# A change to a kernel

A Trainium2 kernel in raw Bass. Each change is traced through the code before it is run; then its result is given, and at the end why.

## The inputs

From the reference program:

~~~python
kernel_name = 'mk_xattn_seq_d2_seqx_r4_0e3ea5'
~~~

The reference program's inputs, by name, type and shape:

~~~text
x: float32 [8, 256, 512]
ctx_2048: float32 [8, 256, 512]
mask_1x1xSxS2_fc1: float32 [1, 1, 256, 256]
mask_Bx1xSxS2_ff1: float32 [8, 1, 256, 256]
L0_xattn_ln1_w: float32 [512]
L0_xattn_ln1_b: float32 [512]
L0_xattn_ln2_w: float32 [512]
L0_xattn_ln2_b: float32 [512]
L0_xattn_maa_x: float32 [512]
L0_xattn_maa_w: float32 [512]
L0_xattn_maa_k: float32 [512]
L0_xattn_maa_v: float32 [512]
L0_xattn_maa_r: float32 [512]
L0_xattn_maa_g: float32 [512]
L0_xattn_maa_w1: float32 [512, 160]
L0_xattn_maa_w2: float32 [5, 32, 512]
L0_xattn_time_decay: float32 [512]
L0_xattn_decay_w1: float32 [512, 64]
L0_xattn_decay_w2: float32 [64, 512]
L0_xattn_faaaa: float32 [32, 16, 1]
L0_xattn_Wr: float32 [512, 512]
L0_xattn_Wk: float32 [512, 512]
L0_xattn_Wv: float32 [512, 512]
L0_xattn_Wg: float32 [512, 512]
L0_xattn_Wo: float32 [512, 512]
L0_xattn_gn_w: float32 [512]
L0_xattn_gn_b: float32 [512]
L0_xattn_fmaa_k: float32 [512]
L0_xattn_fmaa_r: float32 [512]
L0_xattn_fWk: float32 [512, 512]
L0_xattn_fWr: float32 [512, 512]
L0_xattn_fWv: float32 [512, 512]
L1_xattn_ln1_s: float32 [512]
L1_xattn_ln1_b: float32 [512]
L1_xattn_w_qkv: float32 [512, 1536]
L1_xattn_b_qkv: float32 [1536]
L1_xattn_w_ao: float32 [512, 512]
L1_xattn_b_ao: float32 [512]
L1_xattn_ln2_s: float32 [512]
L1_xattn_ln2_b: float32 [512]
L1_xattn_w_q: float32 [512, 512]
L1_xattn_b_q: float32 [512]
L1_xattn_w_kv: float32 [512, 1024]
L1_xattn_b_kv: float32 [1024]
L1_xattn_w_co: float32 [512, 512]
L1_xattn_b_co: float32 [512]
L1_xattn_ln3_s: float32 [512]
L1_xattn_ln3_b: float32 [512]
L1_xattn_w1: float32 [512, 2048]
L1_xattn_b1: float32 [2048]
L1_xattn_w2: float32 [2048, 512]
L1_xattn_b2: float32 [512]
~~~

## The kernel

This version passes the check below. Parts that the changes do not touch are left out, as marked.

~~~python
from contextlib import ExitStack
import concourse.bass as bass
from concourse import mybir
F32 = mybir.dt.float32
F32R = mybir.dt.float32r
ALU = mybir.AluOpType
ACT = mybir.ActivationFunctionType
P = 128
B = 8
L = 256
C = 512
CT = C // P
TT = L // P
S = 16
# ... lines 15 to 20 left out
FF = 4 * C
# ... lines 22 to 32 left out
class Count:
    def __init__(self, sem, per, ahead=0):
        self.sem, self.per, self.ahead = sem, per, ahead
    def at(self, n, k):
        return (n + self.ahead) * self.per + k
    def all(self, n):
        return (n + self.ahead + 1) * self.per
# ... lines 40 to 48 left out
def grant(eng, counts):
    for c in counts:
        if c.ahead:
            eng.sem_inc(c.sem, c.ahead * c.per)
def credit(eng, counts):
    for c in counts:
        eng.sem_inc(c.sem, c.per)
class Shared:
    def __init__(self, ctx, nc):
        def sb(name, shape, dtype=F32):
            return ctx.enter_context(nc.sbuf_tensor(f"shared_{name}", shape, dtype))
        self.wide = [[sb(f"w{i}_{part}", [P, CT, C], F32R) for part in ("hi", "lo")] for i in range(4)]
        self.lnT = [sb(f"lnT_{part}", [P, CT, L], F32R) for part in ("hi", "lo")]
# ... lines 62 to 95 stand in the diff
                 passed, parts=1, slots=CT):
        sb = lambda tile, shape: ctx.enter_context(nc.sbuf_tensor(f"{name}_ln_{tile}", shape, F32))
        self.nc, self.x, self.x_loaded, self.passed = nc, x, x_loaded, passed
# ... lines 99 to 116 left out
    def vector_moments(self, dve, n, par, with_eps=True):
        dve.wait_ge(self.x_loaded.sem, self.x_loaded.all(n))
# ... lines 119 to 143 left out
    def scalar_normalise(self, act, n, par):
        act.wait_ge(self.offset_done.sem, self.offset_done.all(n))
        act.wait_ge(self.turned_done.sem, self.turned_done.all(n - 1))
        for t in range(TT):
            r = act.activation(self.normed[:, t, :], self.x[par][:, t, :], ACT.Identity,
                               bias=self.offset[:, t:t + 1], scale=self.rstd[:, t:t + 1])
# ... lines 150 to 167 left out
    def scalar_out(self, act, n, part=0, before=None, scale=None, shift=None):
# ... lines 169 to 173 left out
        for c in self.channels(part):
            r = act.activation(self.out(c), self.turned[:, c % self.slots, :], ACT.Identity,
                               bias=(self.shift if shift is None else shift)[:, c:c + 1],
# ... lines 177 to 187 stand in the diff
    def tile(self, i):
        return self.stage[i % self.STAGES][:, :].rearrange("p (c l) -> p c l", l=self.chunks[i][3])
    def sync_load(self, sp, i):
        if i >= self.STAGES:
            sp.wait_ge(self.done.sem, i + 1 - self.STAGES)
        sp.dma_start(self.tile(i), self.chunks[i][0]).then_inc(self.staged[i % self.STAGES].sem, 16)
    def scalar_hi(self, act, i):
        act.wait_ge(self.staged[i % self.STAGES].sem, 16 * (i // self.STAGES + 1))
        act.activation(self.chunks[i][1], self.tile(i), ACT.Copy).then_inc(self.hi_done.sem, 1)
# ... lines 197 to 200 left out
def split_product(pe, out, a, b, start, stop):
    pe.matmul(out, a[0], b[0], start=start, stop=False)
    pe.matmul(out, a[0], b[1], start=False, stop=False)
    return pe.matmul(out, a[1], b[0], start=False, stop=stop)
def time_mix(nc, held, x_in, x_out, first_state, v_rows, weights):
    with ExitStack() as ctx:
        def sb(name, shape):
            return ctx.enter_context(nc.sbuf_tensor(f"tm_{name}", shape, F32))
        sem = counter(held, nc, "tm")
# ... lines 210 to 253 left out
        bank = [ctx.enter_context(nc.psum_tensor(f"tm_ps{i}", [P, CT, L], F32)) for i in range(3)]
        ps_mix, ps_proj, ps_y = bank
        ps_turn = ctx.enter_context(nc.psum_tensor("tm_ps_turn", [P, 2, L], F32))
        wide = ctx.enter_context(nc.psum_tensor("tm_wide", [P, 2, L], F32))
        weights_in = sem("weights_in", 0)
        passed = sem("passed", 0)
        first_in = sem("first_in", 0)
        proj_in = sem("proj_in", 0)
        x_loaded = sem("x_loaded", 16)
# ... lines 263 to 329 left out
        def _(sp):
# ... lines 331 to 366 left out
            def start():
# ... lines 368 to 387 left out
                sp.sem_inc(v_stored.sem, v_stored.per)
                load_x(2, 0)
            def step(n, par, prev_batch=True, next_batch=True, third_next=True):
                load_unit(n, par, RING - 1)
                if next_batch:
                    load_s0(n + 1, 1 - par)
                load_unit(n, par, RING)
                if prev_batch:
                    load_residual(n - 1)
                load_unit(n, par, RING + 1)
                if third_next:
                    load_x(n + 3, 1 - par)
                for u in range(RING + 2, UNITS):
                    load_unit(n, par, u)
                if next_batch:
                    store_v(n + 1, 1 - par)
                    for u in range(RING - 1):
                        load_unit(n + 1, 1 - par, u)
            def finish(n):
# ... lines 407 to 419 stand in the diff
            dve.memset(half[:, :], -0.5).then_inc(consts_done.sem, 1)
            dve.memset(warm[:, :], 1.0).then_inc(warm_set.sem, 1)
# ... lines 422 to 425 left out
            dve.memset(wide[:, :, 0:1], 0.0).then_inc(consts_done.sem, 1)
# ... lines 427 to 430 left out
            def scale_weights():
                dve.wait_ge(first_in.sem, 16 * 5)
# ... lines 433 to 546 left out
            def step(n, par, prev_batch, next_batch, second_next):
                for u in range(UNITS):
# ... lines 549 to 583 left out
                    if u == 7 and next_batch:
                        now_part(n + 1, 1 - par, 1)
            def finish(n):
                norm_rstd(n)
# ... lines 588 to 594 stand in the diff
            def unit_kv(n, par, u):
                c, h = u // 2, u % 2
                buf = unit[u % RING]
                pool.wait_ge(unit_loaded[u % RING].sem, unit_loaded[u % RING].at(n, 16 * (u // RING + 1)))
                if u == 0:
                    pool.wait_ge(proj_out.sem, proj_out.at(n, K))
                    pool.wait_ge(s0_centred.sem, s0_centred.all(n))
                    pool.wait_ge(read_out.sem, read_out.at(n - 1, UNITS - 1))
                else:
                    pool.wait_ge(read_out.sem, read_out.at(n, u - 1))
                pool.tensor_tensor(buf[:, :, 1:L], buf[:, :, 1:L],
                                   kT[par][:, c, 1:L].unsqueeze(1).broadcast_to([P, UW, L - 1]), ALU.mult)\
                    .then_inc(kv_done.sem, 1)
                pool.tensor_copy(buf[:, :, 0:1], s0[par][:, c, h * UW:(h + 1) * UW].unsqueeze(2))\
                    .then_inc(s0_used.sem, 1)
            def step(n, par, prev_batch, next_batch, second_next):
                for u in range(1, UNITS):
# ... lines 612 to 618 stand in the diff
            act.wait_ge(consts_done.sem, 8)
            act.activation(unused[:, :], eps[:, :], ACT.Sqrt)
            act.wait_ge(first_in.sem, 16 * 5)
# ... lines 622 to 697 left out
            def norm_scale(n):
                act.wait_ge(y_normed.sem, y_normed.all(n))
                for c in range(CT):
                    r = act.activation(y_sb[:, c, :], y_sb[:, c, :], ACT.Identity,
                                       bias=vec["gn_b"][:, c:c + 1], scale=vec["gn_w"][:, c:c + 1])
# ... lines 703 to 759 left out
            def finish(n):
                y_square(n)
                norm_std(n)
                place_rstd(n)
# ... lines 764 to 770 stand in the diff
            def hidden(n, later):
                pe.wait_ge(ln.out_done.sem, ln.out_done.all(n))
                if later:
# ... lines 774 to 950 left out
            def finish(n):
# ... lines 952 to 957 left out
                    keep_warm(1)
# ... lines 959 to 965 stand in the diff
            return ctx.enter_context(nc.sbuf_tensor(f"cm_{name}", shape, dtype))
        def parts(name, shape):
            return [sb(f"{name}_{part}", shape, F32R) for part in ("hi", "lo")]
        sem = counter(held, nc, "cm")
        w = {f: parts(f"w{f}", [P, CT, C]) for f in "krv"}
        chunks = [(weights["fW" + f][:, c:c + 2, :], w[f][0][:, c:c + 2, :], w[f][1][:, c:c + 2, :], C)
# ... lines 972 to 990 left out
        ps_turn = shared.two_banks(6)
        ps_k = shared.two_banks(0)
# ... lines 993 to 999 stand in the diff
        res_loaded = sem("res_loaded", 16)
# ... lines 1001 to 1005 left out
        k_ps = sem("k_ps", 1, 1)
# ... lines 1007 to 1018 left out
        ln = LayerNorm(ctx, nc, "cm", sem, x, x_loaded, ps_turn,
                       lambda eng, n, _: eng.wait_ge(mixed_done["r"].sem, mixed_done["r"].all(n - 1)),
                       lambda c: xc[:, c, 1:L + 1],
                       lambda eng, n: eng.wait_ge(mixed_done["r"].sem, mixed_done["r"].all(n - 1)),
# ... lines 1023 to 1026 left out
        def _(sp):
            grant(sp, [x_stored])
            def load(n, par):
                sp.wait_ge(ln.stats_done.sem, ln.stats_done.all(n - 1))
                sp.sem_inc(passed.sem, 1)
                sp.wait_ge(ln.normed_done.sem, ln.normed_done.all(n - 2))
                sp.sem_inc(passed.sem, 1)
                rows = x_in[n, :, :] if n < B else x_out[0, :, :]
                sp.dma_start(x[par][:, :, :], rows.rearrange("(t p) c -> p t c", p=P)).then_inc(x_loaded.sem, 16)
# ... lines 1036 to 1040 left out
            def first():
                sp.dma_start(x[0][:, :, :], x_in[0, :, :].rearrange("(t p) c -> p t c", p=P))\
                  .then_inc(x_loaded.sem, 16)
                for tile, name in [(fixed, "fixed"), (vecs, "chan_vecs"), (prev, "prev0")]:
                    sp.dma_start(tile[:, :, :], weights[name]).then_inc(first_in.sem, 16)
                for i in range(6):
                    split.sync_load(sp, i)
                for i in range(2):
                    sp.dma_start(shared.att_vecs[i][:, :, :], weights[("sa_vecs", "ca_vecs")[i]]).then_inc(next_vecs_in.sem, 16)
# ... lines 1050 to 1095 left out
            def first():
                norm(0, 0)
                for i in range(2):
                    split.vector_lo(dve, i)
                mix(0)
                mixed_lo(0, "k", k_ps)
                mixed_lo(0, "r", r_ps)
                for i in range(2, 6):
                    split.vector_lo(dve, i)
# ... lines 1105 to 1152 left out
            def first():
                for i in range(2):
                    split.scalar_hi(act, i)
                ln.scalar_out(act, 0, before=(xc, prev))
                mixed_hi(0, "k", k_ps)
                mixed_hi(0, "r", r_ps)
                for i in range(2, 6):
                    split.scalar_hi(act, i)
# ... lines 1161 to 1179 left out
        def _(pe):
            grant(pe, [ln.turned_done, k_ps, r_ps, v_ps])
            pe.wait_ge(first_in.sem, 16 * 3)
            def back(n):
# ... lines 1184 to 1200 left out
                pe.wait_ge(split.done.sem, 6)
# ... lines 1202 to 1208 left out
            def next_projections():
                pe.wait_ge(split.done.sem, 6 + 4)
                pe.wait_ge(next_split.sem, 1)
                pe.wait_ge(relu_done.sem, relu_done.all(B - 1))
                for f, out in ((0, shared.bank(1)), (1, shared.bank(0))):
                    for m in range(2):
                        for c in range(CT):
                            split_product(pe, out[:, m, :], [a[:, c, m * P:(m + 1) * P] for a in shared.wide[f]],
                                          [a[:, c, :] for a in shared.lnT], c == 0, c == CT - 1)
            ln.tensor_turn(pe, 0)
# ... lines 1219 to 1237 stand in the diff
    name = "at"
    with ExitStack() as ctx:
        def sb(tile, shape, dtype=F32):
            return ctx.enter_context(nc.sbuf_tensor(f"{name}_{tile}", shape, dtype))
        def parts(tile, shape):
            return [sb(f"{tile}_{part}", shape, F32R) for part in ("hi", "lo")]
        sem = counter(held, nc, name)
        PAIRS = NH // 2
        GROUPS = NH // HC
        LIVE = 4
        TURNED = 8
        wq, wk, wv, wo = shared.wide
        next_chunks = [(weights[1][f][:, c:c + 2, :], w[0][:, c:c + 2, :], w[1][:, c:c + 2, :], C)
# ... lines 1251 to 1256 stand in the diff
        ln_b.append(shared.ff_vecs[:, 1, :])
        bo = [sb(f"bo{i}", [P, C]) for i in range(2)]
        ident = shared.fixed[:, 0, :]
# ... lines 1260 to 1262 left out
        lnT_parts = shared.lnT
        src = sb("src", [P, CT, L])
        src_parts = [lnT_parts, parts("src", [P, CT, L])]
        qT_parts = parts("qT", [P, CT, L])
        kT_parts = parts("kT", [P, CT, L])
# ... lines 1268 to 1279 left out
        res = sb("res", [P, TT, C])
        ps_dense, ps_score, ps_turn, ps_mixed = ([shared.bank(2 * k + i) for i in range(2)] for k in range(4))
# ... lines 1282 to 1288 stand in the diff
        src_loaded = sem("src_loaded", 16)
        mask_loaded = sem("mask_loaded", 16)
# ... lines 1291 to 1300 left out
        q_ps = sem("q_ps", 2)
        k_ps = sem("k_ps", 2)
        v_ps = sem("v_ps", 2, 1)
        q_hi_done = sem("q_hi_done", 2)
        k_hi_done = sem("k_hi_done", 2)
        q_split = sem("q_split", 2)
        k_split = sem("k_split", 2)
# ... lines 1308 to 1324 left out
        ln = LayerNorm(ctx, nc, name, sem, x, x_loaded, None, None, None, None,
                       None, None, ident, half, passed, parts=2)
# ... lines 1327 to 1329 left out
        def _(sp):
# ... lines 1331 to 1342 left out
            def load_source(n, par):
                b = n - B
                sp.wait_ge(src_split.sem, src_split.all(b - 1))
                sp.sem_inc(passed.sem, 1)
# ... lines 1347 to 1349 left out
                sp.sem_inc(passed.sem, 1)
                sp.wait_ge(low_done.sem, low_done.all(n - 2))
                sp.sem_inc(passed.sem, 1)
                load_mask(1, b, 1 - par)
            def load_residual(n, layer):
                sp.wait_ge(x_stored.sem, x_stored.all(n - 1))
                sp.sem_inc(passed.sem, 1)
                sp.dma_start(res[:, :, :], x_of[layer][n - layer * B, :, :].rearrange("(t p) c -> p t c", p=P))\
                  .then_inc(res_loaded.sem, 16)
            def store(n, layer):
                sp.wait_ge(x_added.sem, x_added.all(n))
                sp.sem_inc(passed.sem, 1)
                sp.dma_start(x_of[layer + 1][n - layer * B, :, :].rearrange("(t p) c -> p t c", p=P), res[:, :, :])\
                  .then_inc(x_stored.sem, 16)
            def start():
                credit(sp, [x_loaded])
                load_mask(0, 0, 0)
                load_x(1, 1, 0)
# ... lines 1368 to 1373 stand in the diff
                if ahead >= 1 and (layer if next_layer is None else next_layer) == 1:
                    load_source(n + 1, 1 - par)
                if ahead == 2:
                    load_x(n + 2, par, layer if second_layer is None else second_layer)
                if second_layer == 1:
# ... lines 1379 to 1385 stand in the diff
            def finish(n):
# ... lines 1387 to 1405 stand in the diff
        @block.vector
        def _(dve):
# ... lines 1408 to 1420 left out
            def lowest(n, par, layer, h):
                m = 1 - par if layer else 0
                dve.wait_ge(masked.sem, masked.at(n, h + 1))
                dve.sem_inc(passed.sem, 1)
# ... lines 1425 to 1437 left out
            def proj_low(n, hi_done, halves, bias, bank, part, done):
                dve.wait_ge(hi_done.sem, hi_done.at(n, part + 1))
                for i in range(2):
                    c = 2 * part + i
                    r = dve.scalar_tensor_tensor(halves[1][:, c, :], ps_dense[bank][:, i, :], bias[:, c:c + 1],
                                                 halves[0][:, c, :], ALU.add, ALU.subtract)
                r.then_inc(done.sem, 1)
            def invert_sums(n, par):
# ... lines 1446 to 1449 left out
                dve.tensor_copy(wide_inv[:, :, :].rearrange("p t (h d) -> p t h d", d=HD),
                                row_inv[:, :, :].unsqueeze(3).broadcast_to([P, TT, NH, HD])).then_inc(inv_wide.sem, 1)
# ... lines 1452 to 1469 left out
            def step(n, par, layer, first=False, prev_layer=None, next_layer=None, second=False, next_batch=True):
                prev_batch = not first
                before = layer if prev_layer is None else prev_layer
# ... lines 1473 to 1478 stand in the diff
                        for i in (2 * s - 8, 2 * s - 7):
                            resplit.vector_lo(dve, 8 * layer + i)
# ... lines 1481 to 1484 left out
                    if s == 1:
                        if prev_batch:
# ... lines 1487 to 1497 stand in the diff
                        for part in range(2):
                            ln_low(n + 1, part)
                    if s == 5:
                        if prev_batch:
# ... lines 1502 to 1512 stand in the diff
                invert_sums(n, n % 2)
                normalise(n)
# ... lines 1515 to 1521 stand in the diff
            def masks_of(i, slot):
                pool.wait_ge(mask_loaded.sem, mask_loaded.all(i))
                pool.sem_inc(passed.sem, 1)
# ... lines 1525 to 1527 left out
                pool.sem_inc(passed.sem, 1)
                pool.tensor_scalar(mask_add[slot][:, :, :], mask_add[slot][:, :, :], -10000.0, 10000.0, ALU.mult, ALU.add)\
                    .then_inc(mask_done.sem, 1)
            def add_bias(n, layer):
                pool.wait_ge(res_loaded.sem, res_loaded.all(n))
                pool.wait_ge(bo_in.sem, 32)
                pool.tensor_tensor(res[:, :, :], res[:, :, :],
                                   bo[layer][:, :].unsqueeze(1).broadcast_to([P, TT, C]), ALU.add).then_inc(biased.sem, 1)
# ... lines 1536 to 1538 left out
            def step(n, par, layer, first=False, prev_layer=None, next_layer=None, second=False, next_batch=True):
                if not first:
                    add_bias(n - 1, layer if prev_layer is None else prev_layer)
# ... lines 1542 to 1548 stand in the diff
            credit(act, [lnT_done, ln_hi_done])
            def proj_high(n, ready, halves, bias, bank, part, done):
                act.wait_ge(ready.sem, ready.at(n, part + 1))
                act.wait_ge(score_ps.sem, score_ps.at(n - 1, (part + 1) * PAIRS // 2))
                for i in range(2):
                    c = 2 * part + i
                    r = act.activation(halves[0][:, c, :], ps_dense[bank][:, i, :], ACT.Identity, bias=bias[:, c:c + 1])
                r.then_inc(done.sem, 1)
            def v_copy(n, par, t):
                act.wait_ge(v_ps.sem, v_ps.at(n, t + 1))
                act.wait_ge(mixed_ps.sem, mixed_ps.all(n - 2))
                act.activation(v[par][:, t, :], rows[t], ACT.Copy).then_inc(v_out.sem, 1)
            def ln_out(n, part, layer):
# ... lines 1562 to 1564 left out
                for i in range(2):
                    c = 2 * part + i
                    r = act.activation(lnT[:, c, :], ps_mixed[1][:, i, :], ACT.Identity,
                                       bias=ln_b[layer][:, c:c + 1], scale=ln_s[layer][:, c:c + 1])
# ... lines 1569 to 1581 left out
            def exps(n, par, h):
# ... lines 1583 to 1586 left out
                for t in range(TT):
                    r = act.activation(prob[h % LIVE][:, t, :], low[h % LIVE][:, t, :], ACT.Exp,
                                       bias=low_min[h % LIVE][:, t:t + 1], scale=-1.0,
# ... lines 1590 to 1599 left out
            def mixed_high(n, layer):
                act.wait_ge(mixed_done.sem, mixed_done.all(n))
                act.wait_ge(out_ps.sem, out_ps.all(n - 1))
                for c in range(CT):
                    r = act.activation(mixedT_parts[0][:, c, :], mixedT[:, c, :], ACT.Identity, bias=b_v[layer][:, c:c + 1])
                r.then_inc(mixed_hi_done.sem, 1)
# ... lines 1606 to 1612 stand in the diff
                    resplit.scalar_hi(act, i)
            def step(n, par, layer, first=False, prev_layer=None, next_layer=None, second=False, next_batch=True):
                prev_batch = not first
                before = layer if prev_layer is None else prev_layer
                later = layer if next_layer is None else next_layer
# ... lines 1618 to 1623 stand in the diff
                    elif prev_batch:
                        for h in (2 * s - 4, 2 * s - 3):
                            prob_copy(n - 1, NH + h)
                    if s in (4, 6):
# ... lines 1628 to 1654 stand in the diff
                        if s == 3:
                            next_weights(n, (8 * layer, 8 * layer + 1), q_ps)
                        if s == 4:
# ... lines 1658 to 1670 stand in the diff
            credit(pe, [ln.turned_done])
# ... lines 1672 to 1741 left out
            def dense(n, par, layer, later, s, prev_batch, next_batch):
# ... lines 1743 to 1759 left out
                if s == 5 and next_batch:
                    pe.wait_ge(v_out.sem, v_out.all(n))
                    pe.wait_ge(ln_split.sem, ln_split.all(n + 1))
                    if later > layer:
                        pe.wait_ge(resplit.done.sem, 2)
                    project(q_ps, wq, lnT_parts, 1, 0)
                if s == 6 and next_batch:
                    if prev_batch:
                        pe.wait_ge(x_added.sem, x_added.at(n - 1, 1))
                    else:
                        pe.wait_ge(k_split.sem, k_split.all(n))
                    if later:
                        pe.wait_ge(src_split.sem, src_split.all(n + 1 - B))
                    if later > layer:
                        pe.wait_ge(resplit.done.sem, 4)
                    project(k_ps, wk, src_parts[later], 0, 0)
                if s == 7 and prev_batch:
                    if next_batch:
                        pe.wait_ge(q_split.sem, q_split.at(n + 1, 1))
# ... lines 1779 to 1781 left out
            def start():
                pe.sem_inc(q_ps.sem, 1)
                pe.sem_inc(k_ps.sem, 1)
            def ff_hidden(g, tiles):
# ... lines 1786 to 1793 stand in the diff
                    pe.wait_ge(resplit.done.sem, 6)
                for s in range(PAIRS):
                    if second and s == 4:
                        pe.wait_ge(resplit.done.sem, 8)
# ... lines 1798 to 1811 left out
            def finish(n):
                turn(n, PAIRS - 1)
                pe.wait_ge(resplit.done.sem, 14)
# ... lines 1815 to 1825 left out
                by_rows(out_ps, mixedT_parts, wo, 0, 0)
# ... lines 1827 to 1833 stand in the diff
        def sb(name, shape, dtype=F32):
            return ctx.enter_context(nc.sbuf_tensor(f"ff_{name}", shape, dtype))
        sem = counter(held, nc, "ff")
        w1 = shared.wide
        w2 = [sb(f"w2_{part}", [P, FF // P, C], F32R) for part in ("hi", "lo")]
        w1_chunks = [(weights["w1"][:, c:c + 2, 3 * C:4 * C], w1[3][0][:, c:c + 2, :], w1[3][1][:, c:c + 2, :], C)
                     for c in (0, 2)]
        w2_chunks = [(weights["w2"][:, k:k + 2, :], w2[0][:, k:k + 2, :], w2[1][:, k:k + 2, :], C)
# ... lines 1842 to 1863 stand in the diff
        x_stored = sem("x_stored", 16, 2)
# ... lines 1865 to 1868 left out
        pre_done = sem("pre_done", GROUPS, 1)
# ... lines 1870 to 1878 left out
        ln = LayerNorm(ctx, nc, "ff", sem, x, x_loaded, ps_turn,
                       lambda eng, n, _: eng.wait_ge(ln_out().sem, ln_out().all(n - 1)),
                       lambda c: lnT[:, c, :],
                       lambda eng, n: eng.wait_ge(ln_done.sem, ln_done.all(n - 1)),
# ... lines 1883 to 1889 left out
        def _(sp):
            grant(sp, [x_stored])
            def load(n, par):
                sp.wait_ge(ln.stats_done.sem, ln.stats_done.all(n - 1))
                sp.sem_inc(passed.sem, 1)
                sp.wait_ge(x_stored.sem, x_stored.all(n - 2))
                sp.sem_inc(passed.sem, 1)
                sp.dma_start(x[par][:, :, :], x_in[n, :, :].rearrange("(t p) c -> p t c", p=P))\
                  .then_inc(x_loaded.sem, 16)
            def store(n, par):
                sp.wait_ge(x_added.sem, x_added.all(n))
                sp.sem_inc(passed.sem, 1)
# ... lines 1902 to 1921 stand in the diff
            grant(dve, [ln.stats_done, ln_done, gelu_done, hid_done, x_added])
# ... lines 1923 to 1931 left out
            def square(n, g):
                u, poly = pre[g % 2][:, :, :], gel[g % 2][:, :, :]
                dve.wait_ge(pre_done.sem, pre_done.at(n, g + 1))
# ... lines 1935 to 1954 left out
            def first():
                square(0, 0)
                for i in range(2):
                    split.vector_lo(dve, i)
# ... lines 1959 to 1982 left out
            def last(n, par):
                for g in range(1, GROUPS):
                    gelu(n, g - 1)
# ... lines 1986 to 1992 stand in the diff
            def cube(n, g):
                pool.wait_ge(poly_done.sem, poly_done.at(n, g + 1))
                pool.tensor_tensor(gel[g % 2][:, :, :], gel[g % 2][:, :, :], pre[g % 2][:, :, :], ALU.mult)\
                    .then_inc(cube_done.sem, 1)
            def front(n, par, first=False):
                if first:
                    pool.wait_ge(x_loaded.sem, x_loaded.all(0))
# ... lines 2000 to 2002 left out
                pool.wait_ge(b2_in.sem, 16)
                pool.tensor_tensor(x[par][:, :, :], x[par][:, :, :],
                                   b2[:, :].unsqueeze(1).broadcast_to([P, TT, C]), ALU.add).then_inc(biased.sem, 1)
            def first():
                credit(pool, [ln.rstd_done])
                cube(0, 0)
                front(0, 0, True)
            def step(n, par, first=False):
                cube(n, 1)
                cube(n, 2)
                front(n + 1, 1 - par)
                cube(n, 3)
                cube(n + 1, 0)
# ... lines 2016 to 2027 stand in the diff
                act.wait_ge(hid_ps.sem, hid_ps.all(n - 1))
                act.activation(lnT_parts[0][:, :, :], lnT[:, :, :], ACT.Copy).then_inc(ln_hi_done.sem, 1)
            def pre_copy(n, g):
                act.wait_ge(hid_ps.sem, hid_ps.at(n, g + 1))
                act.wait_ge(gelu_done.sem, gelu_done.at(n, g - 1))
                for c in range(CT):
                    r = act.activation(pre[g % 2][:, c, :], ps_hid[g % 2][:, c, :], ACT.Identity,
                                       bias=b1[:, g * CT + c:g * CT + c + 1])
                r.then_inc(pre_done.sem, 1)
            def tanhs(n, g):
                act.wait_ge(cube_done.sem, cube_done.at(n, g + 1))
# ... lines 2039 to 2051 stand in the diff
                ln_hi(n + 1)
                tanhs(n, GROUPS - 1)
                if first:
                    for i in (8, 9):
                        split.scalar_hi(act, i)
                pre_copy(n + 1, 0)
            def last(n, par):
                for g in range(1, GROUPS):
# ... lines 2060 to 2066 stand in the diff
            credit(pe, [ln.turned_done])
            def hidden(n, g):
                if g == 0:
                    pe.wait_ge(ln_done.sem, ln_done.all(n))
                pe.wait_ge(pre_done.sem, pre_done.at(n, g - 1))
# ... lines 2072 to 2086 left out
            def first():
                pe.sem_inc(hid_ps.sem, 2)
            def step(n, par, first=False):
# ... lines 2090 to 2092 left out
                if first:
                    pe.wait_ge(split.done.sem, 2)
                output(n, 0)
                if first:
                    pe.wait_ge(split.done.sem, 4)
                hidden(n, 3)
                if first:
                    pe.wait_ge(split.done.sem, 6)
                output(n, 1)
                ln.tensor_turn(pe, n + 1)
                if first:
                    pe.wait_ge(split.done.sem, 8)
                output(n, 2)
                hidden(n + 1, 0)
                if first:
                    pe.wait_ge(split.done.sem, 10)
                output(n, 3)
            def last(n, par):
                hidden(n, 1)
                hidden(n, 2)
                output(n, 0)
                hidden(n, 3)
# ... lines 2115 to 2121 stand in the diff
    ctx_rows = ins["ctx"]
    first_state = ctx_rows[:, 2:2 + S, :].rearrange("b s c -> b (s c)").rearrange("b (p s) -> b p s", s=S)
    time_mix(nc, held, ins["x"], xs[0], first_state, v_rows, ins)
    end_phase(nc, held)
    with ExitStack() as ctx:
        shared = Shared(ctx, nc)
        channel_mix(nc, held, xs[0], xs[1], ins, shared)
        end_phase(nc, held)
        ff_weights = {"vecs": ins["ff_vecs"], "w1": ins["w1"], "w2": ins["w2"], "b1": ins["b1"], "b2": ins["b2"]}
# ... lines 2131 to 2195 left out
def kernel(**inputs):
# ... lines 2197 to 2201 left out
    for name, a in layouts(inputs).items():
        arrays[f"in_{name}"] = a
        ins[name] = nc.dram_tensor(f"in_{name}", a.shape, mybir.dt.from_np(a.dtype), kind="ExternalInput").ap()
# ... lines 2205 to 2210 left out
~~~

## The check

Each version is built for the chip and then run in the instruction-level simulator with its race detector on. The run must end, and the outputs must be finite and agree with the reference within bounds. A version can fail by a data race, a semaphore race, a deadlock, NaN or inf, wrong values, a read of memory that it has not written, or a refusal by the build. The simulator fills memory that was never written with NaN and refuses most reads of bytes that still belong to an earlier tile.

## Change 1, to the kernel above

~~~diff
--- before.py
+++ after.py
@@ -62,34 +62,24 @@
         self.fixed = sb("fixed", [P, 2, P])
         self.att_vecs = [sb(f"att_vecs{i}", [P, 5, CT]) for i in range(2)]
         self.ff_vecs = sb("ff_vecs", [P, 2, CT])
+        self.ff_b1 = sb("ff_b1", [P, FF // P])
+        self.stage = [sb(f"stage{i}", [P, CT * L]) for i in range(4)]
+        self.ff_pre = [self.stage[2 + i][:, :].rearrange("p (c l) -> p c l", l=L) for i in range(2)]
         self.banks = ctx.enter_context(nc.psum_tensor("shared_banks", [P, 8, C], F32))
     def bank(self, i, l=L):
         return self.banks[:, i, :].rearrange("p (t l) -> p t l", l=l)
     def two_banks(self, i, l=L):
         return self.banks[:, i:i + 2, :].rearrange("p b (t l) -> p (b t) l", l=l)
-def over_batches(eng, first, step, last):
-    first()
-    with eng.Fori(0, B // 2 - 1) as i:
-        for par in range(2):
-            step(i * 2 + par, par)
-    step(B - 2, 0)
-    last(B - 1, 1)
-def over_first_and_batches(eng, first, step, last):
+def over_first_and_batches(first, step, last):
     first()
     step(0, 0, True)
-    with eng.Fori(0, B // 2 - 1) as i:
-        for par in (1, 0):
-            step(i * 2 + (2 - par), par)
+    for n in range(1, B - 1):
+        step(n, n % 2)
     last(B - 1, 1)
-def over_four_stages(eng, start, step, finish):
+def over_four_stages(start, step, finish):
     start()
-    step(0, 0, False, True, True)
-    with eng.Fori(0, B // 2 - 2) as i:
-        for par in (1, 0):
-            step(i * 2 + (2 - par), par, True, True, True)
-    step(B - 3, 1, True, True, True)
-    step(B - 2, 0, True, True, False)
-    step(B - 1, 1, True, False, False)
+    for n in range(B):
+        step(n, n % 2, n > 0, n < B - 1, n < B - 2)
     finish(B - 1)
 class LayerNorm:
     def __init__(self, ctx, nc, name, sem, x, x_loaded, turned, turned_free, out, out_free, scale, shift, ident, half,
@@ -177,11 +167,11 @@
                                scale=(self.scale if scale is None else scale)[:, c:c + 1])
         r.then_inc(self.out_done.sem, 1)
 class SplitWeights:
-    def __init__(self, ctx, nc, name, sem, chunks, stages=4):
+    def __init__(self, ctx, nc, name, sem, chunks, stages=4, shared=()):
         self.chunks = chunks
         self.STAGES = stages
-        self.stage = [ctx.enter_context(nc.sbuf_tensor(f"{name}_stage{i}", [P, CT * L], F32))
-                      for i in range(self.STAGES)]
+        self.stage = list(shared) + [ctx.enter_context(nc.sbuf_tensor(f"{name}_stage{i}", [P, CT * L], F32))
+                                     for i in range(stages - len(shared))]
         self.staged = [sem(f"{name}_staged{i}", 0) for i in range(self.STAGES)]
         self.hi_done = sem(f"{name}_w_hi_done", 0)
         self.done = sem(f"{name}_w_done", 0)
@@ -407,13 +397,8 @@
                 load_residual(n)
                 sp.wait_ge(x_stored.sem, x_stored.all(n))
             start()
-            step(0, 0, prev_batch=False)
-            with sp.Fori(0, B // 2 - 2) as i:
-                for par in (1, 0):
-                    step(i * 2 + (2 - par), par)
-            step(B - 3, 1, third_next=False)
-            step(B - 2, 0, third_next=False)
-            step(B - 1, 1, next_batch=False, third_next=False)
+            for n in range(B):
+                step(n, n % 2, n > 0, n < B - 1, n < B - 3)
             finish(B - 1)
         @block.vector
         def _(dve):
@@ -588,7 +573,7 @@
                 for i in range(2):
                     norm_apply(n, i)
                 gate(n, n % 2)
-            over_four_stages(dve, start, step, finish)
+            over_four_stages(start, step, finish)
         @block.gpsimd
         def _(pool):
             pool.wait_ge(consts_done.sem, 8)
@@ -612,7 +597,7 @@
                     unit_kv(n, par, u)
                 if next_batch:
                     unit_kv(n + 1, 1 - par, 0)
-            over_four_stages(pool, lambda: unit_kv(0, 0, 0), step, lambda n: None)
+            over_four_stages(lambda: unit_kv(0, 0, 0), step, lambda n: None)
         @block.scalar
         def _(act):
             grant(act, [proj_out, std_done, y_copied, wide_done, x_added, ln.normed_done])
@@ -764,7 +749,7 @@
                 norm_scale(n)
                 result_out(n)
                 store(n)
-            over_four_stages(act, start, step, finish)
+            over_four_stages(start, step, finish)
         @block.tensor
         def _(pe):
             grant(pe, [ln.turned_done, proj_ps, now_ps, now_read, unit_summed, mix_ps])
@@ -959,7 +944,7 @@
                 keep_warm(6)
                 for t in range(TT):
                     output(n, 0, t)
-            over_four_stages(pe, start, step, finish)
+            over_four_stages(start, step, finish)
 def channel_mix(nc, held, x_in, x_out, weights, shared):
     with ExitStack() as ctx:
         def sb(name, shape, dtype=F32):
@@ -993,7 +978,7 @@
         ps_r = shared.two_banks(2, C)
         ps_v = shared.two_banks(4, C)
         first_in = sem("first_in", 0)
-        split = SplitWeights(ctx, nc, "cm", sem, chunks)
+        split = SplitWeights(ctx, nc, "cm", sem, chunks, 4, shared.stage)
         passed = sem("passed", 0)
         consts_done = sem("consts_done", 0)
         x_loaded = sem("x_loaded", 16)
@@ -1219,19 +1204,16 @@
             for n in range(B):
                 back(n)
             next_projections()
-def over_two_layers(eng, start, step, finish):
+def over_two_layers(start, step, finish):
     start()
     step(0, 0, 0, first=True)
-    with eng.Fori(0, B // 2 - 1) as i:
-        for par in (1, 0):
-            step(i * 2 + (2 - par), par, 0)
+    for n in range(1, B - 1):
+        step(n, n % 2, 0)
     step(B - 1, 1, 0, next_layer=1)
     step(B, 0, 1, prev_layer=0)
     step(B + 1, 1, 1, prev_layer=1, second=True)
-    with eng.Fori(0, B // 2 - 2) as i:
-        for par in (0, 1):
-            step(i * 2 + (B + 2 + par), par, 1)
-    step(2 * B - 2, 0, 1)
+    for n in range(B + 2, 2 * B - 1):
+        step(n, n % 2, 1)
     step(2 * B - 1, 1, 1, next_layer=2, next_batch=False)
     finish(2 * B - 1)
 def attentions(nc, held, x_in, x_mid, x_out, source, masks_in, weights, ff_weights, shared):
@@ -1251,6 +1233,7 @@
                        for f, w in (("q", wq), ("k", wk), ("v", wv), ("o", wo)) for c in (0, 2)]
         next_chunks += [(ff_weights["w1"][:, c:c + 2, g * C:(g + 1) * C], w[0][:, c:c + 2, :], w[1][:, c:c + 2, :], C)
                         for g, w in enumerate((wq, wk, wv)) for c in (0, 2)]
+        next_chunks += [(ff_weights["w2"][:, k:k + 2, :], None, None, C) for k in (0, 2)]
         vecs = shared.att_vecs
         ln_s, ln_b, b_q, b_k, b_v = ([vecs[layer][:, i, :] for layer in range(2)] for i in range(5))
         ln_s.append(shared.ff_vecs[:, 0, :])
@@ -1282,7 +1265,8 @@
         rows = [p[:, :, :].rearrange("p t l -> p (t l)") for p in ps_dense]
         bo_in = sem("bo_in", 0)
         ff_vecs_in = sem("ff_vecs_in", 0)
-        resplit = SplitWeights(ctx, nc, "at_next", sem, next_chunks, 2)
+        ff_hidden_ps = sem("ff_hidden_ps", 0)
+        resplit = SplitWeights(ctx, nc, "at_next", sem, next_chunks, 2, shared.stage[:2])
         passed = sem("passed", 0)
         consts_done = sem("consts_done", 0)
         x_loaded = sem("x_loaded", 16)
@@ -1368,6 +1352,7 @@
                 for layer in range(2):
                     sp.dma_start(bo[layer][:, :], weights[layer]["bo"].unsqueeze(0).broadcast_to([P, C])).then_inc(bo_in.sem, 16)
                 sp.dma_start(shared.ff_vecs[:, :, :], ff_weights["vecs"]).then_inc(ff_vecs_in.sem, 16)
+                sp.dma_start(shared.ff_b1[:, :], ff_weights["b1"]).then_inc(ff_vecs_in.sem, 16)
             def step(n, par, layer, first=False, prev_layer=None, next_layer=None, second_layer=None, ahead=2):
                 if not first:
                     load_residual(n - 1, layer if prev_layer is None else prev_layer)
@@ -1379,7 +1364,7 @@
                     for i in range(0, 2) if next_layer is None else range(2, 8):
                         resplit.sync_load(sp, i)
                 if second_layer == 2:
-                    for i in range(8, 10) if next_layer is None else range(10, 14):
+                    for i in range(8, 10) if next_layer is None else range(10, 16):
                         resplit.sync_load(sp, i)
                 if not first:
                     store(n - 1, layer if prev_layer is None else prev_layer)
@@ -1387,19 +1372,17 @@
                 load_residual(n, 1)
                 store(n, 1)
                 sp.wait_ge(x_stored.sem, x_stored.all(n))
+                for staged in resplit.staged:
+                    sp.wait_ge(staged.sem, 16 * len(next_chunks) // 2)
             start()
             step(0, 0, 0, first=True)
-            with sp.Fori(0, B // 2 - 2) as i:
-                for par in (1, 0):
-                    step(i * 2 + (2 - par), par, 0)
-            step(B - 3, 1, 0)
+            for n in range(1, B - 2):
+                step(n, n % 2, 0)
             step(B - 2, 0, 0, second_layer=1)
             step(B - 1, 1, 0, next_layer=1, second_layer=1)
             step(B, 0, 1, prev_layer=0)
-            with sp.Fori(0, B // 2 - 2) as i:
-                for par in (1, 0):
-                    step(i * 2 + (B + 2 - par), par, 1)
-            step(2 * B - 3, 1, 1)
+            for n in range(B + 1, 2 * B - 2):
+                step(n, n % 2, 1)
             step(2 * B - 2, 0, 1, second_layer=2)
             step(2 * B - 1, 1, 1, next_layer=2, second_layer=2, ahead=0)
             finish(2 * B - 1)
@@ -1473,6 +1456,14 @@
                 later = layer if next_layer is None else next_layer
                 for s in range(PAIRS):
                     mask_scores(n, par, layer, s)
+                    if s == 2:
+                        proj_low(n, q_hi_done, qT_parts, b_q[layer], 1, 1, q_split)
+                    if s == 3:
+                        proj_low(n, k_hi_done, kT_parts, b_k[layer], 0, 1, k_split)
+                    if s == 6 and next_batch:
+                        proj_low(n + 1, q_hi_done, qT_parts, b_q[later], 1, 0, q_split)
+                    if s == 7 and next_batch:
+                        proj_low(n + 1, k_hi_done, kT_parts, b_k[later], 0, 0, k_split)
                     for h in (2 * s, 2 * s + 1):
                         lowest(n, par, layer, h)
                     if later > layer and 4 <= s < 7:
@@ -1487,11 +1478,9 @@
                             invert_sums(n - 1, 1 - par)
                         ln.vector_normalise(dve, n + 1, 1 - par)
                     if s == 2:
-                        proj_low(n, q_hi_done, qT_parts, b_q[layer], 1, 1, q_split)
                         if prev_batch:
                             normalise(n - 1)
                     if s == 3:
-                        proj_low(n, k_hi_done, kT_parts, b_k[layer], 0, 1, k_split)
                         if prev_batch:
                             mixed_low(n - 1, before)
                     if s == 4:
@@ -1502,11 +1491,7 @@
                             residual(n - 1, 0)
                         if later and next_batch:
                             src_low(n + 1)
-                    if s == 6 and next_batch:
-                        proj_low(n + 1, q_hi_done, qT_parts, b_q[later], 1, 0, q_split)
                     if s == 7:
-                        if next_batch:
-                            proj_low(n + 1, k_hi_done, kT_parts, b_k[later], 0, 0, k_split)
                         if prev_batch:
                             residual(n - 1, 1)
             def finish(n):
@@ -1515,7 +1500,7 @@
                 mixed_low(n, 1)
                 for t in range(TT):
                     residual(n, t)
-            over_two_layers(dve, start, step, finish)
+            over_two_layers(start, step, finish)
         @block.gpsimd
         def _(pool):
             pool.wait_ge(consts_done.sem, 1)
@@ -1542,7 +1527,7 @@
                 ln.gpsimd_rstd(pool, n + 1)
                 if next_batch and (layer if next_layer is None else next_layer):
                     masks_of(n + 2 - B, par)
-            over_two_layers(pool, start, step, lambda n: add_bias(n, 1))
+            over_two_layers(start, step, lambda n: add_bias(n, 1))
         @block.scalar
         def _(act):
             grant(act, [prob_done, probT_done, raw_done])
@@ -1606,7 +1591,7 @@
             def start():
                 proj_high(0, q_ps, qT_parts, b_q[0], 1, 0, q_hi_done)
                 proj_high(0, k_ps, kT_parts, b_k[0], 0, 0, k_hi_done)
-                act.wait_ge(ff_vecs_in.sem, 16)
+                act.wait_ge(ff_vecs_in.sem, 32)
             def next_weights(n, chunks, read):
                 act.wait_ge(read.sem, read.all(n))
                 for i in chunks:
@@ -1618,6 +1603,14 @@
                 for s in range(PAIRS):
                     if second and s == 1:
                         next_weights(n - 2, (6, 7), out_ps)
+                    if s == 2:
+                        proj_high(n, q_ps, qT_parts, b_q[layer], 1, 1, q_hi_done)
+                    if s == 3:
+                        proj_high(n, k_ps, kT_parts, b_k[layer], 0, 1, k_hi_done)
+                    if s == 6 and next_batch:
+                        proj_high(n + 1, q_ps, qT_parts, b_q[later], 1, 0, q_hi_done)
+                    if s == 7 and next_batch:
+                        proj_high(n + 1, k_ps, kT_parts, b_k[later], 0, 0, k_hi_done)
                     if s >= 2:
                         for h in (2 * s - 4, 2 * s - 3):
                             prob_copy(n, h)
@@ -1628,27 +1621,20 @@
                         raw_copy(n, s // 2 - 2)
                     if prev_batch and s in (0, 2):
                         raw_copy(n - 1, s // 2 + 2)
-                    if s == 2:
-                        proj_high(n, q_ps, qT_parts, b_q[layer], 1, 1, q_hi_done)
-                    if s == 3:
-                        proj_high(n, k_ps, kT_parts, b_k[layer], 0, 1, k_hi_done)
-                    if s == 6 and next_batch:
-                        proj_high(n + 1, q_ps, qT_parts, b_q[later], 1, 0, q_hi_done)
-                    if s == 7 and next_batch:
-                        proj_high(n + 1, k_ps, kT_parts, b_k[later], 0, 0, k_hi_done)
                     if s == 3 and prev_batch:
                         mixed_high(n - 1, before)
                     if s == 4:
                         ln_high(n + 1, 0, layer)
                         ln_out(n + 1, 1, later)
                         ln_high(n + 1, 1, layer)
+                    if s == 3:
+                        v_copy(n, par, 1)
                     for h in (2 * s, 2 * s + 1):
                         exps(n, par, h)
                     if s == 0:
                         v_copy(n, par, 0)
                     if s == 3:
                         ln_out(n + 1, 0, later)
-                        v_copy(n, par, 1)
                     if s == 5 and next_batch and later:
                         src_high(n + 1)
                     if later > layer:
@@ -1658,13 +1644,20 @@
                             next_weights(n, (8 * layer + 2, 8 * layer + 3), k_ps)
                         if s == 5:
                             next_weights(n, (8 * layer + 4, 8 * layer + 5), v_ps)
+            def ff_pre(g):
+                for c in range(CT):
+                    act.wait_ge(ff_hidden_ps.sem, CT * g + c // 2 * 2 + 2)
+                    act.activation(shared.ff_pre[g][:, c, :], shared.two_banks(2 + 2 * g)[:, c, :], ACT.Identity,
+                                   bias=shared.ff_b1[:, g * CT + c:g * CT + c + 1])
             def finish(n):
                 for h in range(NH - 4, NH):
                     prob_copy(n, h)
                 for g in (2, 3):
                     raw_copy(n, g)
                 mixed_high(n, 1)
-            over_two_layers(act, start, step, finish)
+                for g in range(2):
+                    ff_pre(g)
+            over_two_layers(start, step, finish)
         @block.tensor
         def _(pe):
             grant(pe, [ln.turned_done, v_ps, score_ps, prob_ps, mixed_ps, inv_ps, out_ps])
@@ -1786,8 +1779,9 @@
                 out = shared.two_banks(2 + 2 * g)
                 for m in tiles:
                     for c in range(CT):
-                        split_product(pe, out[:, m, :], [w[:, c, m * P:(m + 1) * P] for w in shared.wide[g]],
-                                      [a[:, c, :] for a in lnT_parts], c == 0, c == CT - 1)
+                        r = split_product(pe, out[:, m, :], [w[:, c, m * P:(m + 1) * P] for w in shared.wide[g]],
+                                          [a[:, c, :] for a in lnT_parts], c == 0, c == CT - 1)
+                    r.then_inc(ff_hidden_ps.sem, 1)
             def step(n, par, layer, first=False, prev_layer=None, next_layer=None, second=False, next_batch=True):
                 prev_batch = not first
                 if prev_layer == 0:
@@ -1827,7 +1821,7 @@
                 pe.wait_ge(x_added.sem, x_added.all(n - 1))
                 by_rows(out_ps, mixedT_parts, wo, 1, 1)
                 ff_hidden(1, (1, 2, 3))
-            over_two_layers(pe, start, step, finish)
+            over_two_layers(start, step, finish)
 def mlp(nc, held, x_in, x_out, weights, shared):
     GROUPS = FF // C
     with ExitStack() as ctx:
@@ -1842,22 +1836,21 @@
                      for k in range(0, FF // P, 2)]
         chunks = w2_chunks[:2] + w1_chunks + w2_chunks[2:]
         vecs = shared.ff_vecs
-        b1 = sb("b1", [P, FF // P])
+        b1 = shared.ff_b1
         b2 = sb("b2", [P, C])
         fixed = shared.fixed
         half = sb("half", [P, TT])
         x = [sb(f"x{i}", [P, TT, C]) for i in range(2)]
         lnT = sb("lnT", [P, CT, L])
         lnT_parts = shared.lnT
-        pre = [sb(f"pre{i}", [P, CT, L]) for i in range(2)]
+        pre = shared.ff_pre
         gel = [sb(f"gel{i}", [P, CT, L]) for i in range(2)]
         hid = [[sb(f"hid_{part}{i}", [P, CT, L], F32R) for i in range(2)] for part in ("hi", "lo")]
         ps_turn = shared.two_banks(6)
         ps_hid = [shared.two_banks(2), shared.two_banks(4)]
         ps_out = shared.two_banks(0, C)
-        first_in = sem("first_in", 0)
         b2_in = sem("b2_in", 0)
-        split = SplitWeights(ctx, nc, "ff", sem, chunks)
+        split = SplitWeights(ctx, nc, "ff", sem, chunks, 4, shared.stage[:2])
         passed = sem("passed", 0)
         consts_done = sem("consts_done", 0)
         x_loaded = sem("x_loaded", 16)
@@ -1902,20 +1895,26 @@
                 sp.dma_start(x_out[n, :, :].rearrange("(t p) c -> p t c", p=P), x[par][:, :, :])\
                   .then_inc(x_stored.sem, 16)
             def first():
-                sp.dma_start(b1[:, :], weights["b1"]).then_inc(first_in.sem, 16)
+                for staged in split.staged[:2]:
+                    sp.sem_inc(staged.sem, 16)
+                for i in (2, 3):
+                    split.sync_load(sp, i)
                 sp.dma_start(x[0][:, :, :], x_in[0, :, :].rearrange("(t p) c -> p t c", p=P))\
                   .then_inc(x_loaded.sem, 16)
-                for i in range(len(chunks)):
+                sp.dma_start(b2[:, :], weights["b2"].unsqueeze(0).broadcast_to([P, C])).then_inc(b2_in.sem, 16)
+                sp.wait_ge(x_loaded.sem, x_loaded.all(0))
+                sp.sem_inc(passed.sem, 1)
+                load(1, 1)
+                for i in range(4, len(chunks)):
                     split.sync_load(sp, i)
-                    if i == 1:
-                        sp.dma_start(b2[:, :], weights["b2"].unsqueeze(0).broadcast_to([P, C])).then_inc(b2_in.sem, 16)
             def step(n, par, first=False):
-                load(n + 1, 1 - par)
+                if not first:
+                    load(n + 1, 1 - par)
                 store(n, par)
             def last(n, par):
                 store(n, par)
                 sp.wait_ge(x_stored.sem, x_stored.all(n))
-            over_first_and_batches(sp, first, step, last)
+            over_first_and_batches(first, step, last)
         @block.vector
         def _(dve):
             dve.memset(half[:, :], -0.5).then_inc(consts_done.sem, 1)
@@ -1986,7 +1985,7 @@
                     square(n, g)
                 gelu(n, GROUPS - 1)
                 back(n, par)
-            over_first_and_batches(dve, first, step, last)
+            over_first_and_batches(first, step, last)
         @block.gpsimd
         def _(pool):
             pool.wait_ge(consts_done.sem, 1)
@@ -2016,12 +2015,11 @@
             def last(n, par):
                 for g in range(1, GROUPS):
                     cube(n, g)
-            over_first_and_batches(pool, first, step, last)
+            over_first_and_batches(first, step, last)
         @block.scalar
         def _(act):
             grant(act, [ln.out_done, pre_done])
             credit(act, [ln.out_done, ln_hi_done])
-            act.wait_ge(first_in.sem, 16)
             def ln_hi(n):
                 ln.scalar_out(act, n)
                 act.wait_ge(ln.out_done.sem, ln.out_done.all(n))
@@ -2039,13 +2037,14 @@
                 act.activation(gel[g % 2][:, :, :], gel[g % 2][:, :, :], ACT.Tanh, scale=0.7978845608028654)\
                    .then_inc(tanh_done.sem, 1)
             def first():
-                pre_copy(0, 0)
+                act.sem_inc(pre_done.sem, 2)
                 for i in range(2):
                     split.scalar_hi(act, i)
             def step(n, par, first=False):
                 for g in range(1, GROUPS):
                     tanhs(n, g - 1)
-                    pre_copy(n, g)
+                    if not first or g > 1:
+                        pre_copy(n, g)
                     if first:
                         for i in (2 * g, 2 * g + 1):
                             split.scalar_hi(act, i)
@@ -2060,7 +2059,7 @@
                     tanhs(n, g - 1)
                     pre_copy(n, g)
                 tanhs(n, GROUPS - 1)
-            over_first_and_batches(act, first, step, last)
+            over_first_and_batches(first, step, last)
         @block.tensor
         def _(pe):
             grant(pe, [ln.turned_done, hid_ps, out_ps])
@@ -2115,7 +2114,7 @@
                 output(n, 1)
                 output(n, 2)
                 output(n, 3)
-            over_first_and_batches(pe, first, step, last)
+            over_first_and_batches(first, step, last)
 def build(nc, ins, out, scratch):
     held = []
     xs, v_rows = scratch
~~~

### Trace

1. The hunks in order.
 - Shared gains `ff_b1` (64 B per partition), four `stage` tiles (4 KiB each) and `ff_pre`, which views stage[2] and stage[3].
 - The `Fori` drivers become Python loops in time_mix, attentions and mlp. `over_batches` goes.
 - SplitWeights takes `shared` tiles. cm uses all four, at uses stage[:2], ff uses stage[:2] plus two of its own.
 - at: two w2 chunks (14, 15) and a `b1` load are added, `ff_vecs_in` is waited to 32, and sp waits for the staged semaphores at its end.
 - at: proj_low, proj_high and v_copy(1) move earlier.
 - at: `ff_pre` evacuates banks 2 to 5 under the new `ff_hidden_ps`.
 - ff: `first_in` goes, stages 0 and 1 are credited, load(1) moves into `first`, and pre_copy is skipped for groups 0 and 1 of batch 0.

2. Do the unrolled loops give the same trips? `over_first_and_batches`: the old i=0..2 with par (1,0) gives 1..6; the new range(1,7) gives 1..6 with par n%2. Four stages: the flag `n < B - 2` is true at 5 and false at 6 and 7, as before. time_mix sp: `n < B - 3` is true at 4 and false at 5, matching `step(B - 3, 1, third_next=False)`. Two layers: the old second loop gave 10..13 and then 14; range(10,15) gives the same. at sp: 1..4 then 5 becomes range(1,6), and 9..12 then 13 becomes range(9,14). All agree in parity as well. No printed call to `over_batches` remains.

3. Space. cm loses 16 KiB of its own and gains 16 KiB shared, plus 64 B. ff loses four stages and two `pre` (24 KiB) and holds 16 KiB shared plus 8 KiB own: level. at had 8 KiB of stages and now carries 16, so it grows by 8 KiB plus 64 B. Known there: wide 64, lnT 8, stage 16, src 4, three parts pairs 24, bo 4, res 4. Other allocations are left out, so the total cannot be formed. The Trainium skill's SBUF page gives about 208 KiB usable; the printed part is far under that.

4. Chunks 14 and 15. Could the extra loads overwrite stage data still being split, or block sp for ever? `sp.wait_ge(self.done.sem, i + 1 - self.STAGES)` asks for done 13 and 14. In step 15, ACT runs hi for 8..13 at s=3..5, and DVE runs `for i in (2 * s - 8, 2 * s - 7)` at s=4..6, so done reaches 14 at DVE s=6. sp then does store(14), which needs residual(14,1) at DVE s=7. Nothing printed up to s=6 needs that store; `ahead=0` means sp owes no loads. Done 13 means chunk 12 has left stage[0]; done 14 does the same for chunk 13 and stage[1]. The `None` destinations are never touched, since scalar_hi and vector_lo stop at 13.

5. The end of at. Each staged semaphore takes 8 loads, 128 in all, and `16 * len(next_chunks) // 2` is 128. The Trainium skill's DMA page says that only the full count means the data landed; this wait is for the full count. Chunk 14 is k=0 in stage[0] and chunk 15 is k=2 in stage[1], the same as ff chunks 0 and 1 (`w2_chunks[:2]`), with l=512 both times.

6. `ff_b1`. Its load and ff_vecs share `ff_vecs_in`, and ACT waits 32, the sum of both, before any step. No partial count is trusted there.

7. `ff_pre`. Bank layout: m=0,1 lie in bank 2 (or 4), m=2,3 in bank 3 (or 5). The wait `CT * g + c // 2 * 2 + 2` is 2,2,4,4 and 6,6,8,8, so ACT reads a bank only after both of its tiles are complete. This needs group 0 issued wholly before group 1 and tiles in order; `ff_hidden(1, (1, 2, 3))` stands last, while the earlier calls are left out. Matmuls complete in program order, so the increment on the last product covers the tile. PSUM read by ACT into SBUF fp32 is legal, and the bias is [P,1]. The destination, stage[2..3], is outside resplit's stage[:2].

8. Is the last ff_pre write ordered before ff's `square(0, 0)`? The activations carry no increment, so the order rests on the phase boundary, and the body of `end_phase` is left out. cm's `next_projections` likewise ends in PE writes without an increment that at reads, so the phase boundary must wait for engine completion there; whether it does the same for ACT is not printed.

9. ff counts. pre_done has per 4 and ahead 1. The grant gives 4 and `act.sem_inc(pre_done.sem, 2)` gives 6; square(0,0) needs 5 and group 1 needs 6. With first, `if not first or g > 1` skips g=1, and pre_copy(0,2) waits gelu_done.at(0,1) before it overwrites pre[0] and brings the count to 7. PE credits hid_ps by 2 as before.

10. ff sp order. Staged 0 and 1 are credited 16; sync_load(4) adds to staged[0] only after done 1, when ACT has passed its first wait. load(1,1) now stands before chunks 4 and up: can it stall? It needs stats_done.all(0) and x_stored 32. The grant covers the 32. Batch 0's norm was made in at, so stats_done must be credited on DVE, in left-out lines; a credit in the opening needs at most chunks 0 and 1, already resident. The wait on x_loaded.all(0) separates the two x loads, and step(0) no longer repeats load(1).

11. The moved proj_high: could it wait on PE work that itself needs a later prob_copy? For part 0, PE does q at `s == 5` and k at `s == 6`; ACT takes them at s=6 and 7, one step later. `turn(n, PAIRS - 1)` in finish shows that pair s-1 is turned in step s, so PE dense(5) needs at most turn(4), hence exps at ACT s=4 and prob_copy of pair 3 at ACT s=5. Both come before ACT s=6. The PE waits on ln_split (DVE s=4), x_added.at(n-1,1) (DVE s=5) and resplit.done 2 and 4 (DVE s=4,5) also come earlier.

12. Part 1, at ACT s=2 and 3, depends on dense lines that are left out; the same one-step lag would put q at PE s=1 and k at s=2. v_copy(1) at s=3 follows prob_copy of pair 1 and mixed_high, so a PE turn(2) needs nothing after it. DVE proj_low at s=2,3,6,7 waits only for the proj_high at the same s, which no longer trails that step's `exps`; hence `lowest` behind it starves nobody.

13. Weighing. Every traced count and slot closes. The riskiest new access is ACT's read of banks 2 to 5 into ff_pre, closed by `act.wait_ge(ff_hidden_ps.sem, CT * g + c // 2 * 2 + 2)`. What stays open is the unseen part-1 dense order (possibly a deadlock, were it later), at's 8 KiB of growth, the phase boundary of step 8 and the stats credit of step 10. The forecast is a pass.

Verdict before the run: it passes the check (chance of passing: 77 in 100).

### Result

The version passed the check. It also gave the right result on a Trainium2 chip.

## Why change 1 passed

A near version failed with a data race:

~~~text
PsumBankConflict: PSUM bank conflict (core 0): Activation READ(shared_banks) and the earlier PE WRITE(shared_banks) both use PSUM bank 3, partitions 0-31, and nothing orders them: the earlier instruction is PE instruction #8325 and engine Activation is only synchronized with PE instructions through #8313.
Prior Instruction I-18947 :  PE Matmult out=[dt.float32@shared_banks_set+1792:[[4096, 128], [1, 256]]] in=[dt.float32r@shared_lnT_hi_set+768:[[1024, 128], [1, 256]], dt.float32r@shared_w0_lo_set+1920:[[2048, 128], [1, 128]]] start_tensor_calc=False stop_tensor_calc=True tile_size=(128, 128) tile_position=(0, 0)  update:S[at_ff_hidden_ps]++1
[cut]
~~~

From that version to this one:

~~~diff
--- before.py
+++ after.py
@@ -1647,5 +1647,5 @@
             def ff_pre(g):
                 for c in range(CT):
-                    act.wait_ge(ff_hidden_ps.sem, CT * g + c + 1)
+                    act.wait_ge(ff_hidden_ps.sem, CT * g + c // 2 * 2 + 2)
                     act.activation(shared.ff_pre[g][:, c, :], shared.two_banks(2 + 2 * g)[:, c, :], ACT.Identity,
                                    bias=shared.ff_b1[:, g * CT + c:g * CT + c + 1])
~~~

`ff_pre` could most easily have broken where ACT reads PSUM that PE is still filling. For group 0, `shared.two_banks(2 + 2 * g)` is banks 2 and 3, two 256-column tiles per bank. So c=2 and c=3 share bank 3.

The near version waited `CT * g + c + 1`. At c=2 that is 3, reached when tile 2 is finished, while PE may still be writing tile 3 into the other half of bank 3. The message names this pair. The PE write is at `shared_banks_set+1792`, which is 3·512 + 256, the second half of bank 3, and it updates `at_ff_hidden_ps`. ACT was synchronized only through #8313, and the write is #8325. The gap of 12 is one tile: four `c` passes of three products.

The passing line, `CT * g + c // 2 * 2 + 2`, waits for 2, 2, 4, 4 and then 6, 6, 8, 8, so each bank is complete before either half is read. The deciding rule is the Trainium skill's PSUM page: two engines must not use one bank and partition quadrant at once, whichever columns they touch. The message enforces it as a bank conflict. That page also says matmuls complete in order, so the increment on a tile's last product covers the tile. The near version on a chip: not run.

The trace in hindsight. Step 7 decided it: it laid out the banks and found the waits 2,2,4,4 and 6,6,8,8, which recount correctly.

Step 12 is false in "no longer trails that step's `exps`": `proj_high` already stood before `exps`; the move put it ahead of `prob_copy` and `raw_copy`. Step 4 is too wide in "sp owes no loads": in step 15 sp still issues `load_residual(14, 1)` and chunks 10 to 15; only the source and x loads are absent.

The pass settles, for these runs, the open doubts: the space in at, the part-1 order of step 12, the phase boundary of step 8 and the stats credit of step 10. Those rested on left-out lines; step 11's lag for `turn` was inferred.

To carry over. When an engine starts reading PSUM tiles as a matmul group finishes them, map each tile to its bank and partition quadrant and check that every read waits for all the tiles there, not only its own, unless PE waits for the read before it writes the others.
